# A change to a kernel

A Trainium2 kernel in raw Bass. Each change is traced through the code before it is run; then its result is given, and at the end why.

## The inputs

The reference program's inputs, by name, type and shape:

~~~text
L0_attn_a_x: float32 [4, 2048, 256]
L0_attn_a_W: float32 [256, 256]
L0_attn_a_b: float32 [256]
L0_attn_b_Wq: float32 [1024, 256]
L0_attn_b_bq: float32 [1024]
L0_attn_b_Wk: float32 [1024, 256]
L0_attn_b_bk: float32 [1024]
L0_attn_b_Wv: float32 [1024, 256]
L0_attn_b_bv: float32 [1024]
L0_attn_b_Wo: float32 [256, 1024]
L0_attn_b_bo: float32 [256]
L0_ffn_W_r: float32 [256, 256]
L0_ffn_W_k: float32 [256, 256]
L0_ffn_W_v: float32 [256, 256]
L0_ffn_mu_r: float32 [256]
L0_ffn_mu_k: float32 [256]
~~~

## The kernel

This version passes the check below. Parts that the changes do not touch are left out, as marked.

~~~python
from contextlib import ExitStack
import concourse.bass as bass
import numpy as np
from concourse import mybir
F32 = mybir.dt.float32
F32R = mybir.dt.float32r
F16 = mybir.dt.float16
BF16 = mybir.dt.bfloat16
U32 = mybir.dt.uint32
ALU = mybir.AluOpType
ACT = mybir.ActivationFunctionType
AX = mybir.AxisListType
P = 128
BATCH, SEQ, C = 4, 2048, 256
NBLK = BATCH * SEQ // P
BPB = SEQ // P
CK = C // P
EPS = 1e-5
HEADS, HD = 16, 64
QKV = HEADS * HD
GROUP = 4
NG = HEADS // GROUP
# ... lines 23 to 30 left out
class Need:
    def __init__(self, eng):
        self.eng = eng
    def __call__(self, sem, count):
        if not isinstance(count, int) or count > 0:
            self.eng.wait_ge(sem, count)
def identity(nc, pool, tile, made, n=1):
    nc.gpsimd.memset(tile[:, :], 0.0).then_inc(made, 1)
    pool.wait_ge(made, n)
    nc.gpsimd.affine_select(out=tile[:, :], in_=tile[:, :], compare_op=ALU.not_equal, fill=1.0,
                            base=0, pattern=[[-1, P]], channel_multiplier=1).then_inc(made, 1)
def ffn_constants(nc, stack):
# ... lines 43 to 100 stand in the diff
        valued = sem("valued")
        stats_made = sem("stats_made")
        mv_made = sem("mv_made")
        veps_made = sem("veps_made")
        rstd_made = sem("rstd_made")
# ... lines 106 to 116 stand in the diff
        r_done = sem("r_done")
        gate_made = sem("gate_made")
# ... lines 119 to 124 stand in the diff
            ba = sb("ba", [P, C])
            vb = sb("vb", [P, BATCH, C])
            value_in = sem("value_in")
# ... lines 128 to 296 stand in the diff
            if value is not None:
                for b in range(BATCH):
# ... lines 299 to 360 stand in the diff
            if value is not None:
                act_e.dma_start(wa[:, :, :], value_wt.rearrange("(k p) c -> p k c", p=P)).then_inc(wa_in, 16)
                act_e.dma_start(ba[:, :], value_b.partition_broadcast(P)).then_inc(wa_in, 16)
            if weights is not None:
                wr_t, wk_t, wv_t, mu_r, mu_k = weights
                for w, ap in ((WR, wr_t), (WK, wk_t)):
                    act_e.dma_start(w_raw[:, w, :, :], ap.rearrange("(k p) c -> p k c", p=P)).then_inc(consts, 16)
                act_e.dma_start(mu[:, R, :], mu_r).then_inc(consts, 16)
                act_e.dma_start(mu[:, K, :], mu_k).then_inc(consts, 16)
                act_e.dma_start(w_v[:, :, :], wv_t.rearrange("(k p) c -> p k c", p=P)).then_inc(wv_in, 16)
                act_e.wait_ge(consts, 16 * 4)
                nc.scalar.activation(w_h[:, :, :, :], w_raw[:, :, :, :], ACT.Copy).then_inc(w_high, 1)
            if value is not None:
                act_e.wait_ge(va_t, BATCH)
# ... lines 375 to 447 stand in the diff
                for b in range(BATCH):
                    for k in range(CK):
                        last = nc.tensor.matmul((k_ps, v_ps)[b // 2][:, b % 2, 0:C],
# ... lines 451 to 512 stand in the diff
        def sb(what, shape, dt=F32):
            return held.enter_context(nc.sbuf_tensor(f"pre_{what}", shape, dt))
        def sem(what):
            return sems.enter_context(nc.semaphore(f"pre_{what}"))
        self.nc = nc
        self.sources = (wq_t, wk_t, wv_t, wo_t)
        self.bias_sources = (bq, bk)
        self.raw = sb("raw", [P, 4, CK * QKV])
        self.w_h = sb("w_h", [P, CK, 3 * QKV], F16)
        self.w_l = sb("w_l", [P, CK, 3 * QKV], F16)
        self.wo_h = sb("wo_h", [P, QKV // P, C], F16)
        self.wo_l = sb("wo_l", [P, QKV // P, C], F16)
        self.bias = sb("bias", [P, 2, QKV // P])
# ... lines 526 to 533 left out
        self.spill = nc.dram_tensor("w_max_of_partitions", (P, 4), F32, kind="Internal").ap()
        self.raw_in = sem("raw_in")
        self.w_maxed = sem("w_maxed")
        self.spilled = sem("spilled")
        self.all_in = sem("all_in")
        self.chain = sem("chain")
# ... lines 540 to 556 stand in the diff
    def target(self, n):
        if n == self.ON:
            return (self.wo_h[:, :, :].rearrange("p a c -> p (a c)"), self.wo_l[:, :, :].rearrange("p a c -> p (a c)"),
# ... lines 560 to 579 stand in the diff
                                    ALU.max).then_inc(self.chain, 1)
            dve.wait_ge(self.chain, 2)
            nc.vector.tensor_scalar(w_pow[:, :].bitcast(U32), self.w_top[:, :].bitcast(U32), EXPONENT, None,
                                    ALU.bitwise_and).then_inc(self.chain, 1)
            dve.wait_ge(self.chain, 3)
            nc.vector.tensor_scalar(w_pow[:, 0:2], w_pow[:, 0:2], S_LEAST, 1.0 / W_TOP, ALU.max, ALU.mult)
            nc.vector.tensor_scalar(w_pow[:, 2:3], w_pow[:, 2:3], O_LEAST, 1.0 / W_TOP, ALU.max, ALU.mult)
            nc.vector.tensor_scalar(w_pow[:, 3:4], w_pow[:, 3:4], O_LEAST, 1.0 / O_TOP, ALU.max,
                                    ALU.mult).then_inc(self.chain, 1)
            dve.wait_ge(self.chain, 4)
            nc.vector.reciprocal(w_up[:, :], w_pow[:, :]).then_inc(self.w_upped, 1)
            dve.wait_ge(self.w_upped, 1)
            nc.vector.tensor_scalar(self.bias[:, 0, :], self.bias[:, 0, :], w_up[:, 0:1], None, ALU.mult)
# ... lines 593 to 610 stand in the diff
    SB = 4
    NS = NBLK // SB
    SPB = SEQ // (SB * P)
    STEPS = NS * NG
    WCOLS = QKV // P
    VE = HD + 1
    HI, LO = 0, 1
    TERMS = ((HI, HI), (HI, LO), (LO, HI))
    QC, KC, VC = 0, QKV, 2 * QKV
    SLOTS = NG + 2 * SB
    HB = 4
    def sem(what):
        return sems.enter_context(nc.semaphore(f"at_{what}"))
    with ExitStack() as mem:
        def sb(what, shape, dt=F32):
            return mem.enter_context(nc.sbuf_tensor(f"at_{what}", shape, dt))
# ... lines 627 to 630 left out
        bias = pre.bias
# ... lines 632 to 640 left out
        stats = sb("stats", [P, SB, 6])
        mv = sb("mv", [P, SB, 2])
        veps = sb("veps", [P, SB])
        rstd = sb("rstd", [P, SB])
        shift = sb("shift", [P, SB])
        power = sb("power", [P, SB])
        eps = sb("eps", [P, SB])
        x_halves = sb("x_halves", [P, 2, SB, C], F16)
        xt = sb("xt", [P, 2, 2, SB, CK, P], F16)
# ... lines 650 to 670 left out
        made = sem("made")
# ... lines 672 to 678 left out
        stored = [sem("stored0"), sem("stored1")]
        stats_made = sem("stats_made")
        mv_made = sem("mv_made")
        veps_made = sem("veps_made")
        rstd_made = sem("rstd_made")
        shift_made = sem("shift_made")
        xn_made = sem("xn_made")
# ... lines 686 to 688 left out
        k_done = [sem("k_first_done"), sem("k_second_done")]
        q_done = [sem("q_first_done"), sem("q_second_done")]
        v_done = [sem("v_first_done"), sem("v_second_done")]
# ... lines 692 to 714 left out
        x_made = sem("x_made")
# ... lines 716 to 719 left out
        def step(t):
# ... lines 721 to 732 left out
        def _(sp):
# ... lines 734 to 762 left out
            def load_tables(S):
                if big(S):
# ... lines 765 to 767 left out
                    at = SB * P * (S % SPB)
# ... lines 769 to 774 left out
            def store(i):
                if step(i):
                    sp.wait_ge(x_made, i + 1)
                    sp.dma_start(x_out[:, i, :], x_res[:, i % 2, :]).then_inc(stored[i % 2], 16)
# ... lines 779 to 797 left out
        def _(pool):
# ... lines 799 to 807 left out
            for kind, half, rule in ((0, 1, until), (1, 0, past), (1, 1, until)):
                part = masks[:, kind, half * P:(half + 1) * P]
# ... lines 810 to 846 left out
            def inverse_std(S):
                if big(S):
                    pool.wait_ge(mv_made, 2 * (S + 1))
                    need(xn_made, S)
                    nc.gpsimd.tensor_tensor(veps[:, :], mv[:, :, 1], eps[:, :], ALU.add).then_inc(veps_made, 1)
                    pool.wait_ge(veps_made, S + 1)
                    nc.gpsimd.tensor_tensor(rstd[:, :], veps[:, :], power[:, :], ALU.pow).then_inc(rstd_made, 1)
# ... lines 854 to 933 left out
            def moments(S, part):
                if big(S):
                    dve.wait_ge(ln_in, 16 * (S + 1))
                    for blk in (2 * part, 2 * part + 1):
                        last = nc.vector.bn_stats(stats[:, blk, :], x_ln[:, blk, :])
                    last.then_inc(stats_made, 1)
                    dve.wait_ge(stats_made, 2 * S + part + 1)
                    need(rstd_made, S)
                    for blk in (2 * part, 2 * part + 1):
                        last = nc.vector.bn_aggr(mv[:, blk, :], stats[:, blk, :])
                    last.then_inc(mv_made, 1)
            def shift_of(S):
                if big(S):
                    dve.wait_ge(rstd_made, S + 1)
                    need(xn_made, S)
                    nc.vector.scalar_tensor_tensor(shift[:, :], mv[:, :, 0], -1.0, rstd[:, :], ALU.mult,
                                                   ALU.mult).then_inc(shift_made, 1)
# ... lines 951 to 1075 left out
            def normalize(S):
                if big(S):
                    act.wait_ge(shift_made, S + 1)
                    for blk in range(SB):
                        last = nc.scalar.activation(x_ln[:, blk, :], x_ln[:, blk, :], ACT.Identity,
                                                    bias=shift[:, blk:blk + 1], scale=rstd[:, blk:blk + 1])
                    last.then_inc(xn_made, 1)
# ... lines 1083 to 1142 left out
            def keys_of(t, half):
                if step(t):
                    r = t // NG % 2
                    pe.wait_ge(xt_in[r], xt_ready(t // NG))
                    need(v_low[half], t)
                    project(r, KC + t % NG * 2 * P, half, k_done[half])
# ... lines 1149 to 1226 left out
        tiles = ffn_constants(nc, sems)
# ... lines 1228 to 1267 left out
~~~

## The check

Each version is built for the chip and then run in the instruction-level simulator with its race detector on. The run must end, and the outputs must be finite and agree with the reference within bounds. A version can fail by a data race, a semaphore race, a deadlock, NaN or inf, wrong values, a read of memory that it has not written, or a refusal by the build. The simulator fills memory that was never written with NaN and refuses most reads of bytes that still belong to an earlier tile. The race detector takes semaphore waits and drains, with what follows from them, as order. Queue order serves between TensorE's matmuls and transposes, except in the row-tile case below; on another engine it does not order a compute instruction's write after an earlier compute instruction's read, whatever the distance. It also counts as data races, when nothing orders them, two engines on one PSUM bank and 32-partition quadrant, reads included; two matmuls from different row tiles of one tiling mode into one bank and quadrant; and two Pool instructions in which different Q7 cores both read or both write the same 16 partitions, the cores being counted from each operand's start partition. A wait on an engine's compute instruction covers its earlier compute instructions. Most reads of SBUF or PSUM bytes last written under another tensor's name are refused, padding included.

## Change 1, to the kernel above

~~~diff
--- before.py
+++ after.py
@@ -43,58 +43,60 @@
     def sb(what, shape, dt=F32):
         return stack.enter_context(nc.sbuf_tensor(f"ffn_{what}", shape, dt))
     return (sb("w_h", [P, 2, CK, C], F32R), sb("w_l", [P, 2, CK, C], F32R), sb("w_v", [P, CK, C]),
-            sb("mu", [P, 2, CK]), sb("ident", [P, P]))
+            sb("mu", [P, 2, CK]), sb("mu_rest", [P, 2, CK]), sb("ident", [P, P]))
 def ffn_phase(nc, sems, name, x_in, x_out, tiles, weights=None, value=None, side=None):
     CB = 4
     N = CB * P
     CHUNKS = NBLK // CB
     CPB = CHUNKS // BATCH
-    SLOTS = 4
+    SLOTS = 6
+    AHEAD = 4
     R, K = 0, 1
     HIGH, LOW = 0, 1
     TERMS = ((HIGH, HIGH), (LOW, HIGH), (HIGH, LOW))
+    RUN = range(-AHEAD, CHUNKS + 1)
+    BEHIND_NTH = {(K, 1): 0, (R, 1): 1, (R, 0): 2, (K, 0): 3}
+    MIX_NTH = {(K, 1): 0, (R, 1): 1, (K, 0): 2, (R, 0): 3}
+    MATRIX_NTH = {K: 0, R: 1}
     def sem(what):
         return sems.enter_context(nc.semaphore(f"{name}_{what}"))
+    def done(c, nth=0, of=1):
+        return of * c + nth + 1
+    def last_first(c, h):
+        return done(c, 1 - h, 2)
+    def real(c):
+        return 0 <= c < CHUNKS
     with ExitStack() as mem:
         def sb(what, shape, dt=F32):
             return mem.enter_context(nc.sbuf_tensor(f"{name}_{what}", shape, dt))
         def bank(what):
             return mem.enter_context(nc.psum_tensor(f"{name}_{what}", [P, 2, 512], F32))
-        if value is not None:
-            x_raw = sb("x_raw", [P, 2, CB, C])
         x = sb("x", [P, SLOTS, CB, C])
-        x_new = sb("x_new", [P, 2, CB, C])
-        xn = sb("xn", [P, CB, C])
-        stats = sb("stats", [P, CB, 6])
-        mv = sb("mv", [P, CB, 2])
-        veps = sb("veps", [P, CB])
-        rstd = sb("rstd", [P, CB])
-        shift = sb("shift", [P, CB])
+        xn = sb("xn", [P, 2, CB, C])
+        stats = sb("stats", [P, 2, CB, 6])
+        mv = sb("mv", [P, 2, CB, 2])
+        veps = sb("veps", [P, 2, CB])
+        rstd = sb("rstd", [P, 2, CB])
+        shift = sb("shift", [P, 2, CB])
         power = sb("power", [P, CB])
         eps = sb("eps", [P, CB])
-        carrier = sb("carrier", [P, 1])
-        xt = sb("xt", [P, 2, CK, N + 1])
-        zero = sb("zero", [P, CK, 1])
-        step = sb("step", [P, CK, N])
+        zero = sb("zero", [P, 2, CK, 1])
+        behind = sb("behind", [P, 2, CK, 2 * N + 1])
         mix = sb("mix", [P, 2, CK, N])
-        mix_h = sb("mix_h", [P, 2, CK, N], F32R)
-        mix_l = sb("mix_l", [P, 2, CK, N], F32R)
+        mix_h = sb("mix_h", [P, 2, 2, CK, N], F32R)
+        mix_l = sb("mix_l", [P, 2, 2, CK, N], F32R)
         relu = sb("relu", [P, CK, N])
         act = sb("act", [P, 2, CK, N])
-        gate = sb("gate", [P, 2, 2 * C])
-        gated = sb("gated", [P, 2, 2 * C])
-        if weights is not None:
-            w_raw = sb("w_raw", [P, 2, CK, C])
-        w_h, w_l, w_v, mu, ident = tiles
+        gate = sb("gate", [P, 2, 2, 2 * C])
+        gated = sb("gated", [P, 2, 2, 2 * C])
+        w_h, w_l, w_v, mu, mu_rest, ident = tiles
         WR, WK = range(2)
         t_ps = bank("t_ps")
         k_ps = bank("k_ps")
         r_ps = bank("r_ps")
         v_ps = bank("v_ps")
-        load = [sem(f"load{s}") for s in range(2 if value is not None else SLOTS)]
-        stored = [sem(f"stored{s}") for s in range(2)]
-        consts = sem("consts")
-        ident_made = sem("ident_made")
+        moved = [sem(f"x{s}_moved") for s in range(SLOTS)]
+        ready = sem("ready")
         wv_in = sem("wv_in")
         w_high = sem("w_high")
         w_low = sem("w_low")
@@ -106,11 +108,11 @@
         shift_made = sem("shift_made")
         xn_made = sem("xn_made")
         t_done = sem("t_done")
-        xt_made = sem("xt_made")
-        step_made = sem("step_made")
+        edge_made = sem("edge_made")
+        behind_made = sem("behind_made")
         mix_made = sem("mix_made")
-        mixh_made = sem("mixh_made")
-        mixl_made = sem("mixl_made")
+        high_made = sem("high_made")
+        low_made = sem("low_made")
         k_done = sem("k_done")
         relu_made = sem("relu_made")
         act_made = sem("act_made")
@@ -119,6 +121,11 @@
         v_done = sem("v_done")
         gated_made = sem("gated_made")
         x_made = sem("x_made")
+        READY = 3 if weights is None else 5
+        if weights is not None:
+            w_raw = sb("w_raw", [P, 2, CK, C])
+            consts = sem("consts")
+            rest_made = sem("rest_made")
         if value is not None:
             value_wt, value_b = value
             wa = sb("wa", [P, CK, C])
@@ -128,169 +135,94 @@
             wa_in = sem("wa_in")
             va_stats = sem("va_stats")
             va_mv = sem("va_mv")
+            va_veps = sem("va_veps")
             va_rstd = sem("va_rstd")
             va_xn = sem("va_xn")
             va_t = sem("va_t")
             va_xt = sem("va_xt")
             va_done = sem("va_done")
             vb_made = sem("vb_made")
-            value_now = sb("value_now", [P, C])
-            value_now_made = sem("value_now_made")
+        def loads(c):
+            return 32 * (c // SLOTS) + 16
+        def stores(c):
+            return 32 * (c // SLOTS) + 32
         def chunk(ap, c):
-            return ap[:, bass.ts(c, CB), :]
+            return ap[:, c * CB:(c + 1) * CB, :]
+        def halved(tile, c, h):
+            return tile[:, c % SLOTS, 2 * h:2 * h + 2, :].rearrange("p a c -> p (a c)")
         block = mem.enter_context(nc.Block())
-        def over_batches(body):
-            def run(eng):
-                body(eng, 0)
-                with eng.Fori(1, BATCH - 1) as b:
-                    body(eng, b)
-                body(eng, BATCH - 1)
-            return run
-        def before(b, s):
-            return not isinstance(b, int) or b * CPB + s > 0
-        def remain(b, s, ahead):
-            return not isinstance(b, int) or b * CPB + s + ahead < CHUNKS
         @block.sync
         def _(sp):
             need = Need(sp)
             if value is not None:
-                for b in range(BATCH):
-                    sp.dma_start(xn[:, b, :], x_in[1, b * BPB, :].partition_broadcast(P)).then_inc(value_in, 16)
-            def fetch(c, s):
-                if value is None:
-                    sp.dma_start(x[:, s, :, :], chunk(x_in, c)).then_inc(load[s], 16)
-                else:
-                    sp.dma_start(x_raw[:, s % 2, :, :], chunk(x_in, c)).then_inc(load[s % 2], 16)
-            for s in range(SLOTS if value is None else 2):
-                fetch(s, s)
-            if value is not None:
-                for s in range(2, 4):
-                    sp.wait_ge(valued, s - 1)
-                    fetch(s, s)
-            if side is not None:
-                side.sync_load(sp)
-            def store(c, s):
-                sp.dma_start(chunk(x_out, c), x_new[:, s % 2, :, :]).then_inc(stored[s % 2], 16)
-            def batch(sp, b):
-                for s in range(CPB):
-                    c = b * CPB + s
-                    if before(b, s):
-                        sp.wait_ge(x_made, c)
-                        store(c - 1, s + 1)
-                    if value is not None and remain(b, s, 4):
-                        sp.wait_ge(valued, c + 3)
-                        fetch(c + 4, s)
-                    if value is None and before(b, s) and remain(b, s, 3):
-                        fetch(c + 3, (s + 3) % SLOTS)
-                    if side is not None and isinstance(b, int):
-                        side.sync(sp, b, s)
-            over_batches(batch)(sp)
-            sp.wait_ge(x_made, CHUNKS)
-            store(CHUNKS - 1, 1)
-            for s in range(2):
-                sp.wait_ge(stored[s], 16 * CHUNKS // 2)
+                sp.dma_start(xn[:, 0, :, :], x_in[1, 0:NBLK:BPB, :].partition_broadcast(P)).then_inc(value_in, 16)
+            def fetch(c):
+                if real(c):
+                    need(moved[c % SLOTS], stores(c - SLOTS))
+                    sp.dma_start(x[:, c % SLOTS, :, :], chunk(x_in, c)).then_inc(moved[c % SLOTS], 16)
+            def store(c):
+                if real(c):
+                    sp.wait_ge(x_made, last_first(c, 0))
+                    sp.dma_start(chunk(x_out, c), x[:, c % SLOTS, :, :]).then_inc(moved[c % SLOTS], 16)
+            for c in RUN:
+                store(c - 1)
+                fetch(c + AHEAD)
+                if side is not None:
+                    side.sync(sp, c)
+            for c in range(CHUNKS - SLOTS, CHUNKS):
+                sp.wait_ge(moved[c % SLOTS], stores(c))
         @block.gpsimd
         def _(pool):
             need = Need(pool)
-            nc.gpsimd.memset(power[:, :], -0.5).then_inc(ident_made, 1)
-            nc.gpsimd.memset(eps[:, :], EPS)
-            nc.gpsimd.memset(zero[:, :, :], 0.0).then_inc(ident_made, 1)
+            nc.gpsimd.memset(power[:, :], -0.5).then_inc(ready, 1)
+            nc.gpsimd.memset(eps[:, :], EPS).then_inc(ready, 1)
+            nc.gpsimd.memset(zero[:, :, :, :], 0.0).then_inc(ready, 1)
             if weights is not None:
-                identity(nc, pool, ident, ident_made, 3)
-            pool.wait_ge(ident_made, 2)
-            def inverse_std(n, made):
-                nc.gpsimd.tensor_tensor(veps[:, :], mv[:, :, 1], eps[:, :], ALU.add).then_inc(veps_made, 1)
-                pool.wait_ge(veps_made, n)
-                nc.gpsimd.tensor_tensor(rstd[:, :], veps[:, :], power[:, :], ALU.pow).then_inc(made, 1)
-            first = 1 if value is not None else 0
+                identity(nc, pool, ident, ready, 4)
+            pool.wait_ge(ready, 3)
             if value is not None:
                 pool.wait_ge(va_mv, 1)
-                inverse_std(1, va_rstd)
-            def next_value(b):
-                if value is not None:
-                    nc.gpsimd.tensor_copy(value_now[:, :], vb[:, b, :]).then_inc(value_now_made, 1)
-            def take(b, slot, loads):
-                if value is None:
-                    return
-                pool.wait_ge(load[slot % 2], 16 * loads)
-                pool.wait_ge(value_now_made, b + 1)
-                row = value_now[:, :].unsqueeze(1).broadcast_to([P, CB, C])
-                nc.gpsimd.tensor_tensor(x[:, slot, :, :], x_raw[:, slot % 2, :, :], row,
-                                        ALU.add).then_inc(valued, 1)
+                nc.gpsimd.tensor_tensor(veps[:, 1, :], mv[:, 1, :, 1], eps[:, :], ALU.add).then_inc(va_veps, 1)
+                pool.wait_ge(va_veps, 1)
+                nc.gpsimd.tensor_tensor(rstd[:, 1, :], veps[:, 1, :], power[:, :], ALU.pow).then_inc(va_rstd, 1)
             def std_of(c):
-                pool.wait_ge(mv_made, c + 1)
-                need(xn_made, c)
-                inverse_std(c + 1 + first, rstd_made)
-            def step_of(c, s):
-                pool.wait_ge(xt_made, c + 1)
-                need(mix_made, 2 * c)
-                for k in range(CK):
-                    nc.gpsimd.tensor_tensor(step[:, k, :], xt[:, s % 2, k, 1:N + 1], xt[:, s % 2, k, 0:N],
-                                            ALU.subtract).then_inc(step_made, 1)
-            if value is not None:
-                pool.wait_ge(vb_made, 1)
-            next_value(0)
-            take(0, 0, 1)
-            std_of(0)
-            take(0, 1, 1)
-            step_of(0, 0)
-            std_of(1)
-            take(0, 2, 2)
-            def add_gated(c, s):
-                need(stored[s % 2], 16 * (c // 2) if isinstance(c, int) else 8 * (c - s % 2))
-                for h in range(2):
-                    pool.wait_ge(gated_made, 2 * c + h + 1)
-                    flat = lambda tile: tile.rearrange("p (h a) c -> p h (a c)", h=2)[:, h]
-                    last = nc.gpsimd.tensor_tensor(flat(x_new[:, s % 2, :, :]), flat(x[:, s % SLOTS, :, :]),
-                                                   gated[:, h, :], ALU.add)
-                last.then_inc(x_made, 1)
-            def batch(pool, b):
-                for s in range(CPB):
-                    c = b * CPB + s
-                    if remain(b, s, 1):
-                        step_of(c + 1, s + 1)
-                    if remain(b, s, 2):
-                        std_of(c + 2)
-                    if remain(b, s, 3) and s == 1 and value is not None:
-                        pool.wait_ge(valued, CPB * (b + 1))
-                    if before(b, s):
-                        add_gated(c - 1, (s + SLOTS - 1) % SLOTS)
-                    if remain(b, s, 3):
-                        ahead = b + (s + 3) // CPB
-                        if s == 1 and value is not None:
-                            next_value(ahead)
-                        if value is not None:
-                            need(x_made, c)
-                        take(ahead, (s + 3) % SLOTS, 2 * ahead + (s + 3) % CPB // 2 + 1)
-            over_batches(batch)(pool)
-            add_gated(CHUNKS - 1, SLOTS - 1)
+                if real(c):
+                    pool.wait_ge(mv_made, c + 1)
+                    need(xn_made, 2 * (c - 1))
+                    nc.gpsimd.tensor_tensor(veps[:, c % 2, :], mv[:, c % 2, :, 1], eps[:, :],
+                                            ALU.add).then_inc(veps_made, 1)
+                    pool.wait_ge(veps_made, c + 1)
+                    nc.gpsimd.tensor_tensor(rstd[:, c % 2, :], veps[:, c % 2, :], power[:, :],
+                                            ALU.pow).then_inc(rstd_made, 1)
+            def add_gated(c, h):
+                if real(c):
+                    pool.wait_ge(gated_made, last_first(c, h))
+                    nc.gpsimd.tensor_tensor(halved(x, c, h), halved(x, c, h), gated[:, c % 2, h, :],
+                                            ALU.add).then_inc(x_made, 1)
+            for c in RUN:
+                std_of(c + 3)
+                add_gated(c, 1)
+                add_gated(c, 0)
         @block.vector
         def _(dve):
             need = Need(dve)
-            def moments(src, n, made):
+            if value is not None:
+                dve.wait_ge(value_in, 16)
                 for j in range(CB):
-                    last = nc.vector.bn_stats(stats[:, j, :], src[:, j, :])
-                last.then_inc(stats_made, 1)
-                dve.wait_ge(stats_made, n)
-                nc.vector.memset(carrier[:, :], 0.0)
+                    last = nc.vector.bn_stats(stats[:, 1, j, :], xn[:, 0, j, :])
+                last.then_inc(va_stats, 1)
+                dve.wait_ge(va_stats, 1)
                 for j in range(CB):
-                    last = nc.vector.bn_aggr(mv[:, j, :], stats[:, j, :])
-                last.then_inc(made, 1)
-            def shift_of(n):
-                dve.wait_ge(rstd_made, n + 1)
-                nc.vector.scalar_tensor_tensor(shift[:, :], mv[:, :, 0], -1.0, rstd[:, :], ALU.mult,
-                                               ALU.mult).then_inc(shift_made, 1)
-            first = 1 if value is not None else 0
-            if value is not None:
-                dve.wait_ge(value_in, 16 * BATCH)
-                moments(xn, 1, va_mv)
+                    last = nc.vector.bn_aggr(mv[:, 1, j, :], stats[:, 1, j, :])
+                last.then_inc(va_mv, 1)
                 dve.wait_ge(va_rstd, 1)
                 for j in range(CB):
-                    last = nc.vector.tensor_scalar(xn[:, j, :], xn[:, j, :], mv[:, j, 0:1], rstd[:, j:j + 1],
-                                                   ALU.subtract, ALU.mult)
+                    last = nc.vector.tensor_scalar(xn[:, 0, j, :], xn[:, 0, j, :], mv[:, 1, j, 0:1],
+                                                   rstd[:, 1, j:j + 1], ALU.subtract, ALU.mult)
                 last.then_inc(va_xn, 1)
             if weights is not None:
                 dve.wait_ge(consts, 16 * 4)
+                nc.vector.tensor_scalar(mu_rest[:, :, :], mu[:, :, :], -1.0, 1.0, ALU.mult, ALU.add).then_inc(rest_made, 1)
                 dve.wait_ge(w_high, 1)
                 nc.vector.tensor_tensor(w_l[:, :, :, :], w_raw[:, :, :, :], w_h[:, :, :, :].bitcast(F32),
                                         ALU.subtract).then_inc(w_low, 1)
@@ -299,62 +231,72 @@
                     dve.wait_ge(va_done, b + 1)
                     nc.vector.tensor_tensor(vb[:, b, :], (k_ps, v_ps)[b // 2][:, b % 2, 0:C],
                                             ba[:, :], ALU.add).then_inc(vb_made, 1)
-            def moments_of(c, slot, loads):
-                if value is None:
-                    dve.wait_ge(load[slot], 16 * loads)
-                else:
-                    dve.wait_ge(valued, c + 1)
-                need(shift_made, c)
-                moments(x[:, slot, :, :], c + 1 + first, mv_made)
-            def mix_of(c, s):
-                need(mixh_made, 2 * c)
-                need(mixl_made, 2 * c)
-                for k in range(CK):
-                    dve.wait_ge(step_made, CK * c + k + 1)
-                    for m in (K, R):
-                        last = nc.vector.scalar_tensor_tensor(
-                            mix[:, m, k, :], step[:, k, :], mu[:, m, k:k + 1], xt[:, s % 2, k, 0:N],
-                            ALU.mult, ALU.add)
-                        if k == CK - 1:
-                            last.then_inc(mix_made, 1)
-            def mix_low(c, n):
-                m = (K, R)[n]
-                dve.wait_ge(mixh_made, 2 * c + n + 1)
-                need((k_done, r_done)[n], 2 * c)
-                nc.vector.tensor_tensor(mix_l[:, m, :, :], mix[:, m, :, :], mix_h[:, m, :, :].bitcast(F32),
-                                        ALU.subtract).then_inc(mixl_made, 1)
-            moments_of(0, 0, 1)
-            shift_of(0)
-            moments_of(1, 1, 1)
-            mix_of(0, 0)
-            shift_of(1)
-            mix_low(0, 0)
-            mix_low(0, 1)
-            def gate_value(c):
-                need(x_made, c)
-                for h in range(2):
-                    dve.wait_ge(gate_made, 2 * c + h + 1)
-                    dve.wait_ge(v_done, 2 * c + h + 1)
-                    nc.vector.tensor_tensor(gated[:, h, :], v_ps[:, h, :], gate[:, h, :],
+            def take(c):
+                if value is not None and real(c):
+                    dve.wait_ge(moved[c % SLOTS], loads(c))
+                    dve.wait_ge(vb_made, c // CPB + 1)
+                    row = vb[:, c // CPB, :].unsqueeze(1).broadcast_to([P, CB, C])
+                    nc.vector.tensor_tensor(x[:, c % SLOTS, :, :], x[:, c % SLOTS, :, :], row,
+                                            ALU.add).then_inc(valued, 1)
+            def moments(c):
+                if real(c):
+                    if value is not None:
+                        dve.wait_ge(valued, c + 1)
+                    else:
+                        dve.wait_ge(moved[c % SLOTS], loads(c))
+                    need(shift_made, c - 1)
+                    for j in range(CB):
+                        last = nc.vector.bn_stats(stats[:, c % 2, j, :], x[:, c % SLOTS, j, :])
+                    last.then_inc(stats_made, 1)
+                    dve.wait_ge(stats_made, c + 1)
+                    need(rstd_made, c - 1)
+                    for j in range(CB):
+                        last = nc.vector.bn_aggr(mv[:, c % 2, j, :], stats[:, c % 2, j, :])
+                    last.then_inc(mv_made, 1)
+            def shift_of(c):
+                if real(c):
+                    dve.wait_ge(rstd_made, c + 1)
+                    need(xn_made, 2 * (c - 1))
+                    nc.vector.scalar_tensor_tensor(shift[:, c % 2, :], mv[:, c % 2, :, 0], -1.0, rstd[:, c % 2, :],
+                                                   ALU.mult, ALU.mult).then_inc(shift_made, 1)
+            def mixed(c, m, k):
+                if real(c):
+                    dve.wait_ge(behind_made, done(c, BEHIND_NTH[m, k], 4))
+                    dve.wait_ge(edge_made, c // 2 + 1)
+                    need(high_made, done(c - 1, MATRIX_NTH[m], 2))
+                    need(low_made, done(c - 1, MATRIX_NTH[m], 2))
+                    at = c % 2 * N
+                    nc.vector.scalar_tensor_tensor(mix[:, m, k, :], t_ps[:, k, :], mu[:, m, k:k + 1],
+                                                   behind[:, m, k, at:at + N], ALU.mult,
+                                                   ALU.add).then_inc(mix_made, 1)
+            def low_of(c, m):
+                if real(c):
+                    dve.wait_ge(high_made, done(c, MATRIX_NTH[m], 2))
+                    need((r_done, k_done)[m], done(c - 2, 1, 2))
+                    nc.vector.tensor_tensor(mix_l[:, c % 2, m, :, :], mix[:, m, :, :],
+                                            mix_h[:, c % 2, m, :, :].bitcast(F32),
+                                            ALU.subtract).then_inc(low_made, 1)
+            def gate_value(c, h):
+                if real(c):
+                    dve.wait_ge(gate_made, last_first(c, h))
+                    dve.wait_ge(v_done, last_first(c, h))
+                    need(x_made, last_first(c - 2, h))
+                    nc.vector.tensor_tensor(gated[:, c % 2, h, :], v_ps[:, h, :], gate[:, c % 2, h, :],
                                             ALU.mult).then_inc(gated_made, 1)
-            def batch(dve, b):
-                for s in range(CPB):
-                    c = b * CPB + s
-                    if remain(b, s, 2):
-                        moments_of(c + 2, (s + 2) % SLOTS, b + (s + 2) // CPB + 1)
-                    if remain(b, s, 1):
-                        mix_of(c + 1, s + 1)
-                    if before(b, s):
-                        gate_value(c - 1)
-                    if remain(b, s, 2):
-                        shift_of(c + 2)
-                    if remain(b, s, 1):
-                        mix_low(c + 1, 0)
-                        mix_low(c + 1, 1)
-                    if side is not None and isinstance(b, int):
-                        side.vector(dve, b, s)
-            over_batches(batch)(dve)
-            gate_value(CHUNKS - 1)
+            for c in RUN:
+                mixed(c + 1, K, 0)
+                mixed(c + 1, R, 0)
+                shift_of(c + 2)
+                take(c + 3)
+                low_of(c + 1, K)
+                low_of(c + 1, R)
+                moments(c + 3)
+                gate_value(c, 1)
+                mixed(c + 2, K, 1)
+                mixed(c + 2, R, 1)
+                gate_value(c, 0)
+                if side is not None:
+                    side.vector(dve, c)
         @block.scalar
         def _(act_e):
             need = Need(act_e)
@@ -375,73 +317,87 @@
                 for b in range(BATCH):
                     nc.scalar.activation(mix[:, b // 2, :, (b % 2) * P:(b % 2 + 1) * P],
                                          t_ps[:, :, b * P:(b + 1) * P], ACT.Copy).then_inc(va_xt, 1)
-            def transposed(c, s):
-                act_e.wait_ge(t_done, c + 1)
-                need(mix_made, 2 * (c - 1))
-                if s % CPB == 0:
-                    before = zero[:, :, :]
-                    act_e.wait_ge(ident_made, 2)
-                else:
-                    before = xt[:, (s - 1) % 2, :, N:N + 1]
-                    need(xt_made, c)
-                nc.scalar.activation(xt[:, s % 2, :, 0:1], before, ACT.Copy)
-                nc.scalar.activation(xt[:, s % 2, :, 1:N + 1], t_ps[:, :, :], ACT.Copy).then_inc(xt_made, 1)
-            def mix_high(c, n):
-                m = (K, R)[n]
-                act_e.wait_ge(mix_made, 2 * c + n + 1)
-                need((k_done, r_done)[n], 2 * c)
-                nc.scalar.activation(mix_h[:, m, :, :], mix[:, m, :, :], ACT.Copy).then_inc(mixh_made, 1)
-            def normalize(c, slot):
-                act_e.wait_ge(shift_made, c + 1)
-                need(t_done, c)
-                for j in range(CB):
-                    last = nc.scalar.activation(xn[:, j, :], x[:, slot, j, :], ACT.Identity,
-                                                bias=shift[:, j:j + 1], scale=rstd[:, j:j + 1])
-                last.then_inc(xn_made, 1)
-            normalize(0, 0)
-            transposed(0, 0)
-            normalize(1, 1)
-            mix_high(0, 0)
-            mix_high(0, 1)
-            def batch(act_e, b):
-                for s in range(CPB):
-                    c = b * CPB + s
-                    if remain(b, s, 1):
-                        transposed(c + 1, s + 1)
-                    for m in range(CK):
-                        act_e.wait_ge(k_done, CK * c + m + 1)
-                        need(act_made, CK * (c - 1) + m + 1)
-                        nc.scalar.activation(relu[:, m, :], k_ps[:, m, :], ACT.Relu).then_inc(relu_made, 1)
-                    for m in range(CK):
-                        act_e.wait_ge(relu_made, CK * c + m + 1)
-                        if not isinstance(b, int) or c > 1:
-                            act_e.wait_ge(v_done, 2 * (c - 1))
-                        nc.scalar.activation(act[:, s % 2, m, :], relu[:, m, :], ACT.Square).then_inc(act_made, 1)
-                    if remain(b, s, 1):
-                        mix_high(c + 1, 0)
-                    if remain(b, s, 2):
-                        normalize(c + 2, (s + 2) % SLOTS)
-                    if remain(b, s, 1):
-                        mix_high(c + 1, 1)
-                    for h in range(2):
-                        act_e.wait_ge(r_done, 2 * c + h + 1)
-                        need(gated_made, 2 * (c - 1) + h + 1)
-                        nc.scalar.activation(gate[:, h, :], r_ps[:, h, :], ACT.Sigmoid).then_inc(gate_made, 1)
-                    if side is not None and isinstance(b, int):
-                        side.scalar(act_e, b, s)
-            over_batches(batch)(act_e)
+            if weights is not None:
+                act_e.wait_ge(rest_made, 1)
+            def edge(c):
+                if real(c) and c % 2 == 0:
+                    need(mix_made, done(c - 2, 3, 4))
+                    if c % CPB == 0:
+                        act_e.wait_ge(ready, 3)
+                        nc.scalar.activation(behind[:, :, :, 0:1], zero[:, :, :, :], ACT.Copy).then_inc(edge_made, 1)
+                    else:
+                        act_e.wait_ge(behind_made, done(c - 1, 3, 4))
+                        nc.scalar.activation(behind[:, :, :, 0:1], behind[:, :, :, 2 * N:2 * N + 1],
+                                             ACT.Copy).then_inc(edge_made, 1)
+            def behind_of(c, m, k):
+                if real(c):
+                    act_e.wait_ge(t_done, last_first(c, k))
+                    need(mix_made, done(c - 2, MIX_NTH[m, k], 4))
+                    if c % 2 == 1:
+                        act_e.wait_ge(edge_made, c // 2 + 1)
+                    at = c % 2 * N + 1
+                    nc.scalar.activation(behind[:, m, k, at:at + N], t_ps[:, k, :], ACT.Copy,
+                                         scale=mu_rest[:, m, k:k + 1]).then_inc(behind_made, 1)
+            def high_of(c, m):
+                if real(c):
+                    act_e.wait_ge(mix_made, done(c, MIX_NTH[m, 0], 4))
+                    need((r_done, k_done)[m], done(c - 2, 1, 2))
+                    nc.scalar.activation(mix_h[:, c % 2, m, :, :], mix[:, m, :, :], ACT.Copy).then_inc(high_made, 1)
+            def normalize(c, part):
+                if real(c):
+                    act_e.wait_ge(shift_made, c + 1)
+                    need(t_done, last_first(c - 2, 0))
+                    if value is not None and c == 0:
+                        act_e.wait_ge(va_t, BATCH)
+                    for j in (2 * part, 2 * part + 1):
+                        last = nc.scalar.activation(xn[:, c % 2, j, :], x[:, c % SLOTS, j, :], ACT.Identity,
+                                                    bias=shift[:, c % 2, j:j + 1], scale=rstd[:, c % 2, j:j + 1])
+                    last.then_inc(xn_made, 1)
+            def relu_of(c, m):
+                if real(c):
+                    act_e.wait_ge(k_done, done(c, m, 2))
+                    need(act_made, last_first(c - 1, m))
+                    nc.scalar.activation(relu[:, m, :], k_ps[:, m, :], ACT.Relu).then_inc(relu_made, 1)
+            def square_of(c, m):
+                if real(c):
+                    act_e.wait_ge(relu_made, done(c, m, 2))
+                    need(v_done, last_first(c - 2, 0))
+                    nc.scalar.activation(act[:, c % 2, m, :], relu[:, m, :], ACT.Square).then_inc(act_made, 1)
+            def sigmoid_of(c, h):
+                if real(c):
+                    act_e.wait_ge(r_done, last_first(c, h))
+                    need(gated_made, last_first(c - 2, h))
+                    nc.scalar.activation(gate[:, c % 2, h, :], r_ps[:, h, :], ACT.Sigmoid).then_inc(gate_made, 1)
+            for c in RUN:
+                relu_of(c, 0)
+                edge(c + 1)
+                behind_of(c + 1, K, 1)
+                behind_of(c + 1, R, 1)
+                relu_of(c, 1)
+                behind_of(c + 1, R, 0)
+                square_of(c, 1)
+                behind_of(c + 1, K, 0)
+                square_of(c, 0)
+                high_of(c + 1, K)
+                high_of(c + 1, R)
+                normalize(c + 2, 1)
+                sigmoid_of(c, 1)
+                normalize(c + 2, 0)
+                sigmoid_of(c, 0)
+                if side is not None:
+                    side.scalar(act_e, c)
         @block.tensor
         def _(pe):
             need = Need(pe)
             w_parts = (w_h, w_l)
             if weights is not None:
-                pe.wait_ge(ident_made, 4)
+                pe.wait_ge(ready, READY)
             if value is not None:
                 pe.wait_ge(va_xn, 1)
                 for b in range(BATCH):
                     for k in range(CK):
                         last = nc.tensor.transpose(t_ps[:, k, b * P:(b + 1) * P],
-                                                   xn[:, b, k * P:(k + 1) * P], ident[:, :])
+                                                   xn[:, 0, b, k * P:(k + 1) * P], ident[:, :])
                     last.then_inc(va_t, 1)
                 pe.wait_ge(va_xt, BATCH)
                 pe.wait_ge(wa_in, 32)
@@ -451,62 +407,62 @@
                                                 mix[:, b // 2, k, (b % 2) * P:(b % 2 + 1) * P], wa[:, k, :],
                                                 start=k == 0, stop=k == CK - 1)
                     last.then_inc(va_done, 1)
-            def transposes(c):
-                pe.wait_ge(xn_made, c + 1)
-                need(xt_made, c)
-                for k in range(CK):
+            def transposes(c, k):
+                if real(c):
+                    pe.wait_ge(xn_made, 2 * (c + 1))
+                    need(mix_made, done(c - 1, MIX_NTH[R, k], 4))
                     for j in range(CB):
                         last = nc.tensor.transpose(t_ps[:, k, j * P:(j + 1) * P],
-                                                   xn[:, j, k * P:(k + 1) * P], ident[:, :])
-                last.then_inc(t_done, 1)
-            transposes(0)
-            if weights is not None:
-                pe.wait_ge(w_low, 1)
-            def values(c, slot):
-                pe.wait_ge(act_made, CK * (c + 1))
-                if weights is not None and isinstance(c, int) and c == 0:
-                    pe.wait_ge(wv_in, 16)
-                for h in range(2):
-                    need(gated_made, 2 * (c - 1) + h + 1)
-                    if value is not None and isinstance(c, int) and c == 0:
+                                                   xn[:, c % 2, j, k * P:(k + 1) * P], ident[:, :])
+                    last.then_inc(t_done, 1)
+            def keys_of(c, m):
+                if real(c):
+                    pe.wait_ge(low_made, done(c, MATRIX_NTH[K], 2))
+                    need(relu_made, done(c - 1, m, 2))
+                    if weights is not None and c == 0:
+                        pe.wait_ge(w_low, 1)
                         pe.wait_ge(vb_made, BATCH)
+                    for n, (wp, xp) in enumerate(TERMS):
+                        for k in range(CK):
+                            last = nc.tensor.matmul(
+                                k_ps[:, m, :], w_parts[wp][:, WK, k, m * P:(m + 1) * P],
+                                (mix_h, mix_l)[xp][:, c % 2, K, k, :],
+                                start=n == 0 and k == 0, stop=n == 2 and k == CK - 1)
+                    last.then_inc(k_done, 1)
+            def receptance(c, h):
+                if real(c):
+                    pe.wait_ge(low_made, done(c, MATRIX_NTH[R], 2))
+                    need(gate_made, last_first(c - 1, h))
+                    for j in range(2):
+                        t = (2 * h + j) * P
+                        for n, (wp, xp) in enumerate(TERMS):
+                            for k in range(CK):
+                                last = nc.tensor.matmul(
+                                    r_ps[:, h, j * C:(j + 1) * C],
+                                    (mix_h, mix_l)[xp][:, c % 2, R, k, t:t + P], w_parts[wp][:, WR, k, :],
+                                    start=n == 0 and k == 0, stop=n == 2 and k == CK - 1)
+                    last.then_inc(r_done, 1)
+            def values(c, h):
+                if real(c):
+                    pe.wait_ge(act_made, last_first(c, 0))
+                    need(gated_made, last_first(c - 1, h))
+                    if weights is not None and c == 0:
+                        pe.wait_ge(wv_in, 16)
                     for j in range(2):
                         t = (2 * h + j) * P
                         for k in range(CK):
-                            last = nc.tensor.matmul(v_ps[:, h, j * C:(j + 1) * C], act[:, slot, k, t:t + P],
+                            last = nc.tensor.matmul(v_ps[:, h, j * C:(j + 1) * C], act[:, c % 2, k, t:t + P],
                                                     w_v[:, k, :], start=k == 0, stop=k == CK - 1)
                     last.then_inc(v_done, 1)
-            def batch(pe, b):
-                for s in range(CPB):
-                    c = b * CPB + s
-                    if remain(b, s, 1):
-                        transposes(c + 1)
-                    pe.wait_ge(mixl_made, 2 * c + 1)
-                    for m in range(CK):
-                        need(relu_made, CK * (c - 1) + m + 1)
-                        for n, (wp, xp) in enumerate(TERMS):
-                            for k in range(CK):
-                                last = nc.tensor.matmul(
-                                    k_ps[:, m, :], w_parts[wp][:, WK, k, m * P:(m + 1) * P],
-                                    (mix_h, mix_l)[xp][:, K, k, :],
-                                    start=n == 0 and k == 0, stop=n == 2 and k == CK - 1)
-                        last.then_inc(k_done, 1)
-                    if before(b, s):
-                        values(c - 1, (s + 1) % 2)
-                    pe.wait_ge(mixl_made, 2 * c + 2)
-                    for h in range(2):
-                        need(gate_made, 2 * (c - 1) + h + 1)
-                        for j in range(2):
-                            t = (2 * h + j) * P
-                            for n, (wp, xp) in enumerate(TERMS):
-                                for k in range(CK):
-                                    last = nc.tensor.matmul(
-                                        r_ps[:, h, j * C:(j + 1) * C],
-                                        (mix_h, mix_l)[xp][:, R, k, t:t + P], w_parts[wp][:, WR, k, :],
-                                        start=n == 0 and k == 0, stop=n == 2 and k == CK - 1)
-                        last.then_inc(r_done, 1)
-            over_batches(batch)(pe)
-            values(CHUNKS - 1, (CHUNKS - 1) % 2)
+            for c in RUN:
+                keys_of(c, 0)
+                keys_of(c, 1)
+                transposes(c + 1, 0)
+                receptance(c, 1)
+                receptance(c, 0)
+                transposes(c + 2, 1)
+                values(c, 1)
+                values(c, 0)
 class Prepared:
     QN, KN, VN, ON = range(4)
     def __init__(self, nc, sems, held, wq_t, wk_t, wv_t, wo_t, bq, bk):
@@ -540,17 +496,19 @@
         self.w_upped = sem("w_upped")
         self.w_high = sem("w_high")
         self.w_low = sem("w_low")
-    def sync_load(self, sp):
-        for n, ap in enumerate(self.sources):
-            sp.dma_start(self.raw[:, n, :].rearrange("p (k c) -> p k c", k=ap.shape[0] // P),
-                         ap.rearrange("(k p) c -> p k c", p=P)).then_inc(self.raw_in, 16)
-        for n, ap in enumerate(self.bias_sources):
-            sp.dma_start(self.bias[:, n, :], ap).then_inc(self.raw_in, 16)
-    def sync(self, sp, b, s):
-        if b == 0 and s == 3:
+    SPILL_AT, SCALE_AT = 3, 5
+    CAST_AT = (6, 8, 10, 12)
+    def sync(self, sp, c):
+        if c == 0:
+            for n, ap in enumerate(self.sources):
+                sp.dma_start(self.raw[:, n, :].rearrange("p (k c) -> p k c", k=ap.shape[0] // P),
+                             ap.rearrange("(k p) c -> p k c", p=P)).then_inc(self.raw_in, 16)
+            for n, ap in enumerate(self.bias_sources):
+                sp.dma_start(self.bias[:, n, :], ap).then_inc(self.raw_in, 16)
+        if c == self.SPILL_AT:
             sp.wait_ge(self.w_maxed, 1)
             sp.dma_start(self.spill, self.w_max[:, :]).then_inc(self.spilled, 16)
-        if b == BATCH - 1 and s == 0:
+        if c == self.SPILL_AT + 1:
             sp.wait_ge(self.spilled, 16)
             sp.dma_start(self.w_all[:, :], self.spill.rearrange("p n -> (p n)").partition_broadcast(P))\
                 .then_inc(self.all_in, 16)
@@ -560,20 +518,20 @@
                     self.raw[:, n, :])
         cols = slice(n * QKV, (n + 1) * QKV)
         return (self.w_h[:, :, cols], self.w_l[:, :, cols], self.raw[:, n, :].rearrange("p (k c) -> p k c", k=CK))
-    def vector(self, dve, b, s):
+    def vector(self, dve, c):
         nc = self.nc
-        if b == 0 and s in (1, 2):
+        if c in (1, 2):
             dve.wait_ge(self.raw_in, 16 * 6)
-            for n in (2 * s - 2, 2 * s - 1):
+            for n in (2 * c - 2, 2 * c - 1):
                 nc.vector.tensor_reduce(self.w_max[:, n:n + 1], self.raw[:, n, :], AX.X, ALU.max,
                                         apply_absolute_value=True)
-        if b == 0 and s == 3:
+        if c == 2:
             nc.vector.tensor_reduce(self.b_max[:, :], self.bias[:, :, :], AX.X, ALU.max,
                                     apply_absolute_value=True).then_inc(self.chain, 1)
             dve.wait_ge(self.chain, 1)
             nc.vector.scalar_tensor_tensor(self.w_max[:, 0:2], self.b_max[:, :], BIAS_SHARE, self.w_max[:, 0:2],
                                            ALU.mult, ALU.max).then_inc(self.w_maxed, 1)
-        if b == BATCH - 1 and s == 0:
+        if c == self.SCALE_AT:
             w_pow, w_up = self.w_pow, self.w_up
             dve.wait_ge(self.all_in, 16)
             nc.vector.tensor_reduce(self.w_top[:, :], self.w_all[:, :].rearrange("p (q n) -> p n q", n=4), AX.X,
@@ -593,18 +551,18 @@
             nc.vector.tensor_scalar(self.bias[:, 1, :], self.bias[:, 1, :], w_up[:, 1:2], None, ALU.mult)
             nc.vector.scalar_tensor_tensor(self.s_scale[:, :], w_pow[:, 0:1], -SCALE, w_pow[:, 1:2], ALU.mult, ALU.mult)
             nc.vector.tensor_tensor(self.o_down[:, :], w_pow[:, 2:3], w_pow[:, 3:4], ALU.mult)
-        if b == BATCH - 1:
-            for n in ((), (0,), (1,), (2, 3))[s]:
-                high, low, raw = self.target(n)
-                dve.wait_ge(self.w_high, n + 1)
-                nc.vector.scalar_tensor_tensor(low, raw, w_up_of(self, n), high, ALU.mult,
-                                               ALU.subtract).then_inc(self.w_low, 1)
-    def scalar(self, act, b, s):
-        if b == BATCH - 1:
-            for n in ((0,), (1,), (2,), (3,))[s]:
-                high, low, raw = self.target(n)
-                act.wait_ge(self.w_upped, 1)
-                self.nc.scalar.activation(high, raw, ACT.Copy, scale=w_up_of(self, n)).then_inc(self.w_high, 1)
+        if c - 1 in self.CAST_AT:
+            n = self.CAST_AT.index(c - 1)
+            high, low, raw = self.target(n)
+            dve.wait_ge(self.w_high, n + 1)
+            nc.vector.scalar_tensor_tensor(low, raw, w_up_of(self, n), high, ALU.mult,
+                                           ALU.subtract).then_inc(self.w_low, 1)
+    def scalar(self, act, c):
+        if c in self.CAST_AT:
+            n = self.CAST_AT.index(c)
+            high, low, raw = self.target(n)
+            act.wait_ge(self.w_upped, 1)
+            self.nc.scalar.activation(high, raw, ACT.Copy, scale=w_up_of(self, n)).then_inc(self.w_high, 1)
 def w_up_of(prepared, n):
     return prepared.w_up[:, n:n + 1]
 def attention_phase(nc, sems, x_in, x_out, pre, bv, bo, cos, sin):
~~~

### Trace

1. Inventory.
- `ffn_constants`: adds `mu_rest` [P,2,CK].
- `ffn_phase` buffers: `SLOTS` 6 and `AHEAD` 4. `x_raw`, `x_new`, `xt`, `step` and `carrier` go. `behind` [P,2,CK,1025] comes. `xn`, `stats`, `mv`, `veps`, `rstd`, `shift`, `mix_h`, `mix_l`, `gate` and `gated` are doubled by parity.
- Semaphores: `moved[6]`, `ready`, `edge_made`, `behind_made`, `high_made`, `low_made`, `rest_made` and `va_veps` come. `value_now` goes.
- SP: flat `RUN`, loads and stores share `moved[slot]`.
- Pool: value add goes to DVE, and the gated add is in place.
- DVE: `take`, `mixed` reading `t_ps`, `low_of`, `gate_value`.
- ACT: `edge`, `behind_of` reading `t_ps`, and split `normalize`.
- PE: transposes, keys, receptance and values per half.
- `Prepared`: hooks keyed by flat `c`.

2. Space. First-phase tiles, if weights, value and side are all present, in bytes per partition: `x` 24576, `xn` 8192, the small statistics, `power`, `eps` and `zero` 400, `behind` 16400, `mix` 8192, `mix_h` with `mix_l` 32768, `relu` 4096, `act` 8192, `gate` with `gated` 16384, `w_raw` 4096, value tiles 7168. That is 130464. Constants are 4096+4096+2048+16+16+512 = 10784. `Prepared` prints 32768+24576+8192+64 = 65600. Sum 206848, plus an inferred 2048 for `w_all`: 208896. The Trainium skill's SBUF page gives about 208 KiB usable, 212992. About 4 KB remains, and the left-out tiles at 526-533 look small by their uses. It fits as far as the printed lines show. PSUM: four tiles of two banks, eight banks, as before.

3. SP slots. CHUNKS is 16 and RUN is -4..16. `fetch(0)` at c=-4: `stores(-6)` = 32*(-1)+32 = 0, so no wait. `fetch(6)` at c=2 waits for `moved[0]` at `stores(0)` = 32, after `store(0)` was issued at c=1. `loads(6)` = 48. `fetch(15)` at c=11 waits for `stores(9)` = 64 on slot 3. Can a load's partial increments mix with a store's on one semaphore? The store waits for `x_made`, which descends from the completed load, and the next load waits for the full store. They never overlap. The final waits cover slots 10..15.

4. Value setup. `xn[:, 0]` is read by the PE transposes and rewritten by `normalize(0, 1)`, which waits `va_t` at BATCH. `stats[:, 1]` is rewritten by `moments(1)`. Its earlier reader, `bn_aggr`, precedes `va_mv`, Pool's `va_rstd` follows that, and DVE waited on `va_rstd`. `mv[:, 1]` was read by the instruction that increments `va_xn`, and DVE later waits `va_done`, which PE raises after `va_xn`. `mix` is rewritten by DVE only after `va_done`. All ordered.

5. `ready`: three memsets give 3, the identity's memset gives 4 and its select gives 5, equal to READY. Pool's rstd reuse: c=2 needs `xn_made` at 2, both parts of chunk 0. `mu_rest`: DVE writes it, and ACT waits `rest_made` before scaling with it. A later phase with no weights reads the shared tile under the same name. `keys_of` at c=0 waits `vb_made` under `weights is not None`. That name exists only with a value, and the calls are left out. Unseen, so no finding.

6. Counts. DVE issues chunk n's mixes as K1, R1 in trip n-2, then K0, R0 in trip n-1. `MIX_NTH` is 0, 1, 2, 3: it agrees. ACT issues K1, R1, R0, K0 in trip n-1: `BEHIND_NTH` agrees. `last_first(c,1)` = 2c+1 and `last_first(c,0)` = 2c+2 fit halves issued 1 then 0.

7. Is there a cycle? Middle trip c=5. ACT's `relu_of(5,0)` needs `k_done`, which needs `low_of(5,K)` from DVE trip 4, before DVE's `mixed(6,K,1)`. That mix waits for ACT trip 5's `behind_of(6,K,1)`, which needs PE trip 4's `transposes(6,1)`, which needs ACT trip 4's `normalize(6)` and `mixed(5,R,1)` of DVE trip 3. No cycle appears.

8. `t_ps` has a new second reader. Each `t_ps[:, k, :]` is a 512-column fp32 bank. Can PE overwrite it early? `transposes(c,k)` waits for `MIX_NTH[R,k]` of c-1, the last of both mixes, and each mix follows its own `behind_of`. PE is ordered against both readers.

9. Can ACT and DVE be in one `t_ps` bank together? Take k=0. ACT issues `behind_of(R,0)` and then `behind_of(K,0)`, the latter being nth 3. DVE's first mix of that bank is K, waiting `done(c, 3, 4)`. Both ACT reads have completed, so bank 0 is clean.

10. Same question for k=1, chunk 0. ACT at c=-1 issues `behind_of(c + 1, K, 1)` and then `behind_of(c + 1, R, 1)`, both reading `t_ps[:, 1, :]`. DVE's `mixed(0,K,1)` waits `behind_made` at `done(0, BEHIND_NTH[K,1], 4)` = 1. That value is met by the first copy alone. `edge_made` at 1 was raised before it. The `high_made` and `low_made` needs are not positive. DVE may then read bank 1 on all 128 partitions while ACT runs the R copy on the same bank.

11. Does anything order that pair indirectly? The ACT side: `behind_of(0,R,1)` waits `t_done` at 1, already met, and `mix_made` at `done(-2,1,4)`, negative. Nothing makes it follow `mixed(0,K,1)`. The DVE side: the work before this mix in trip -2 is the value add for chunk 1 and statistics for chunks 0 and 1, whose waits come from earlier ACT work at most. For middle chunk 6, the preceding waits on ACT, such as `high_made` of chunk 5 and `gate_made` of chunk 4, are all for ACT trip 4 or earlier, while the R copy is in ACT trip 5. `behind_made` at 25 covers only K1, and R1 makes 26. The R copy's own need is `done(4,1,4)` = 18. Unordered in every chunk. The PSUM page says ScalarE-read against VectorE-read on one bank and quadrant collides, and the check counts it.

12. Remaining places. `edge` at even c copies column 2N after `behind_made` `done(c-1,3,4)` and after all mixes of c-2, and odd columns wait `edge_made`. `mix_h` and `mix_l` parity reuse waits for `r_done` or `k_done` of c-2. `gated` reuse waits `x_made` of c-2. `Prepared`: `w_maxed` at c=2, spill at 3, `all_in` at 4, scale at 5, casts at 6, 8, 10, 12 with lows a trip later, so the chain advances.

13. Weighing. Values, counts and space look sound on the printed lines, and no hang shows. The fault is the `t_ps` bank 1 pair: `mixed(c,K,1)` is released after the first of two ACT reads, with no edge in either direction to the second. It exists from chunk 0 and needs no unlucky schedule for a detector that works from ordering. The forecast is a data race by PSUM bank conflict between ScalarE and VectorE.

Verdict before the run: it fails with a data race (chance of passing: 5 in 100).

### Result

The version failed with a data race.

~~~text
PsumBankConflict: PSUM bank conflict (core 0): DVE READ(f1_t_ps) and the earlier Activation READ(f1_t_ps) both use PSUM bank 1, partitions 0-31, and nothing orders them: the earlier instruction is Activation instruction #19 and engine DVE is only synchronized with Activation instructions through #18.
Prior Instruction I-1185 : ACT Activation wait:S[f1_t_done]>=1 out=[dt.float32@f1_behind_set+1026:[[4100, 128], [1, 512]]] in=[dt.float32@f1_t_ps_set+512:[[1024, 128], [1, 512]], 0, dt.float32@ffn_mu_rest_set+1:[[4, 128], [1, 1]], 0] func=ActivationFunctionType.Copy  update:S[f1_behind_made]++1
Current Instruction I-343 : DVE TensorScalarPtr wait:S[f1_edge_made]>=1 out=[dt.float32@f1_mix_set+1536:[[2048, 128], [1, 512]]] in=[dt.float32@f1_t_ps_set+512:[[1024, 128], [1, 512]], dt.float32@ffn_mu_set+3:[[4, 128], [1, 1]], dt.float32@f1_behind_set+3075:[[4100, 128], [1, 512]]] op0=AluOpType.mult reverse0=False op1=AluOpType.add reverse1=False apply_transpose=False is_tensor_scalar_addr=False is_scalar_tensor_tensor=True is_tensor_tensor_scan=False negate_second_output=False  update:S[f1_mix_made]++1
~~~

## Trying a fix

Step 10 found this: Activation instruction #19 is `behind_of(0, R, 1)` on bank 1 of `f1_t_ps`, while the DVE read `mixed(0, K, 1)` is synchronized only through #18, the K copy. The repair must await the later of both copies.

~~~diff
--- before.py
+++ after.py
@@ -262,5 +262,5 @@
             def mixed(c, m, k):
                 if real(c):
-                    dve.wait_ge(behind_made, done(c, BEHIND_NTH[m, k], 4))
+                    dve.wait_ge(behind_made, done(c, max(BEHIND_NTH[K, k], BEHIND_NTH[R, k]), 4))
                     dve.wait_ge(edge_made, c // 2 + 1)
                     need(high_made, done(c - 1, MATRIX_NTH[m], 2))
~~~

Bank 1 mixes now wait for `done(c, 1, 4)` and bank 0 mixes for `done(c, 3, 4)`, so both ACT reads precede every DVE read. `behind_of(c, R, 1)` directly follows the K copy in ACT's queue, and its `mix_made` need concerns chunk c-2, so no cycle arises. No tile or count changes. The remaining risk is a second fault that the early stop hid, perhaps resting on left-out lines. Chance of passing: 87 in 100.

The patched version passed the check.

The patch cures the fault: K's bank 1 mix now waits for both ACT copies. It gives up only an overlap the bank forbids. Bank 0 gains no order, since K's earlier mix there already awaited `done(c, 3, 4)`. The repair was not bound to await the later copy, as "must" has it: an R copy that waited for `mixed(c, K, 1)` would order the pair too (not run).

The forecast's "No tile or count changes" holds for increments; the awaited counts of `mixed(c, K, 1)` and `mixed(c, R, 0)` rise by one. The pass shows no second fault under this check; the patched version was not run on a chip.

## Why change 1 failed

ScalarE and VectorE may not be in one PSUM bank and quadrant together, reads included: the check states it, and the Trainium skill's PSUM page adds that such reads raise `PSUM_COLLISION` and mostly return wrong data. Before the change only ACT read `t_ps` in the chunk loop, and DVE mixed from `xt` in SBUF. A chip could meet this collision whenever the two reads overlap in time (not run).

The trace in hindsight. The forecast was right. Steps 10 and 11 decided it.

A slip in step 3: "The final waits cover slots 10..15". Those are chunks; their slots are 4, 5, 0, 1, 2, 3. Step 1 lists `value_now`, a tile, among the semaphores. Step 12 has `edge` copy column 2N at every even c, but where `c % CPB == 0` it copies `zero`. None of these changed the forecast.

Step 2 inferred the size of `w_all`, whose declaration is left out, and step 5 left the calls open. The patched version, with the same tiles and, apart from the `behind_made` wait in `mixed`, the same counts, settles space, the `vb_made` wait and the absence of a hang under this check.

To carry over. When a change makes a second engine access a PSUM bank, check that each access of the other engine to that bank and quadrant, reads included, is ordered before or after it. A wait for the instruction that produces its operand may cover only some of them.
